# A change to a kernel

A Trainium2 kernel in raw Bass. Each change is traced through the code before it is run; then its result is given, and at the end why.

## The inputs

The reference program's inputs, by name, type and shape:

~~~text
dense_ctx: float32 [1024, 16]
ids: int32 [1024, 39]
tbl_0: float32 [12500, 16]
tbl_1: float32 [125000, 16]
tbl_2: float32 [1250, 16]
tbl_3: float32 [1250, 16]
tbl_4: float32 [12500, 16]
tbl_5: float32 [1000, 16]
tbl_6: float32 [1250, 16]
tbl_7: float32 [12500, 16]
tbl_8: float32 [12500, 16]
tbl_9: float32 [125000, 16]
tbl_10: float32 [1250, 16]
tbl_11: float32 [12500, 16]
tbl_12: float32 [12500, 16]
tbl_13: float32 [125000, 16]
tbl_14: float32 [12500, 16]
tbl_15: float32 [1250, 16]
tbl_16: float32 [1250, 16]
tbl_17: float32 [1250, 16]
tbl_18: float32 [1000, 16]
tbl_19: float32 [1250, 16]
tbl_20: float32 [12500, 16]
tbl_21: float32 [12500, 16]
tbl_22: float32 [125000, 16]
tbl_23: float32 [125000, 16]
tbl_24: float32 [125000, 16]
tbl_25: float32 [1250, 16]
tbl_26: float32 [125000, 16]
tbl_27: float32 [125000, 16]
tbl_28: float32 [125000, 16]
tbl_29: float32 [1250, 16]
tbl_30: float32 [1250, 16]
tbl_31: float32 [1000, 16]
tbl_32: float32 [1250, 16]
tbl_33: float32 [125000, 16]
tbl_34: float32 [12500, 16]
tbl_35: float32 [1000, 16]
tbl_36: float32 [1250, 16]
tbl_37: float32 [12500, 16]
tbl_38: float32 [125000, 16]
W_top1: float32 [272, 512]
b_top1: float32 [512]
W_top2: float32 [512, 256]
b_top2: float32 [256]
W_top3: float32 [256, 1]
L0_rec_W0: float32 [1521, 128]
L0_rec_W1: float32 [4992, 128]
~~~

## The kernel

This version passes the check below.

~~~python
import concourse.bass as bass
from concourse import mybir
from contextlib import ExitStack
BATCH, FIELDS, DIM, CIN = 1024, 39, 16, 128
DENSE, HID1, HID2 = 16, 512, 256
P = 128
PAIR = 2
PAIRS = BATCH // (P * PAIR)
COLS = 512
CHUNK_B = COLS // DIM
TILE_CHUNKS = P // CHUNK_B
CHUNKS = PAIR * TILE_CHUNKS
PAIR_B = PAIR * P
BLOCKS = COLS // P
BLOCK_B = P // DIM
GW = FIELDS + 1
SPLIT = 3
SR = SPLIT * FIELDS
SHIFTS = [(0, 17, 12), (6, 5, 38), (7, 35, 28), (14, 22, 14), (10, 16, 28)]
PRODUCTS = [(0, 1), (0, 2), (1, 2), (0, 3), (1, 3), (1, 4), (2, 4)]
REPS, PRODS = len(SHIFTS), len(PRODUCTS)
KEPT = 3
STEPS = [(1, 0, 1, 0), (2, 0, 2, 1), (3, 0, 2, 3), (4, 1, 2, 5)]
NSTEP = len(STEPS)
STEP_OF = [s for s, (_, _, n, _) in enumerate(STEPS) for _ in range(n)]
PREP, TAIL = 2, 1 + HID1 // P + HID2 // P + 1
def build(nc, ids, tables, sel, ident, block_mask, w0a, w0b, w1, dense_t, wt1, b1, wt2, b2, wt3, out):
    fp32, bf16, i32 = mybir.dt.float32, mybir.dt.bfloat16, mybir.dt.int32
    ALU, ACT = mybir.AluOpType, mybir.ActivationFunctionType
    M1, M2 = HID1 // P, HID2 // P
    ctx = ExitStack()
    with ctx:
        def sb(name, shape, dt=fp32):
            return ctx.enter_context(nc.sbuf_tensor(name, shape, dt))
        def pb(name, shape, dt=fp32):
            return ctx.enter_context(nc.psum_tensor(name, shape, dt))
        def sem(name):
            return ctx.enter_context(nc.semaphore(name))
        ids_all = sb("ids_all", [P, PAIR * PAIRS, FIELDS], i32)
        ids_tile = sb("ids_tile", [P, PAIR, FIELDS], i32)
        emb = sb("emb", [P, PAIR, FIELDS, DIM])
        rest = sb("rest", [P, DIM, FIELDS])
        parts = sb("parts", [P, PAIR, DIM, SPLIT, FIELDS], bf16)
        parts_t = sb("parts_t", [SR, PAIR, P, DIM], bf16)
        kept = sb("kept", [SR, 2, KEPT, COLS])
        prod = sb("prod", [SR, 2, PRODS, COLS])
        x1 = sb("x1", [P, 2, COLS])
        x1_t = sb("x1_t", [P, 2, BLOCKS, CIN])
        emb_diag = sb("emb_diag", [P, 2, BLOCKS, BLOCK_B, GW])
        gram = sb("gram", [P, GW, PAIR_B])
        z12 = sb("z12", [P, 2, PAIR_B])
        dense_sb = sb("dense_sb", [DENSE, PAIR_B])
        h1 = sb("h1", [P, M1, PAIR_B])
        h2 = sb("h2", [P, M2, PAIR_B])
        y_sb = sb("y_sb", [1, PAIR_B])
        sel_f = sb("sel_f", [SR, REPS, SR])
        sel_b = sb("sel_b", [SR, REPS, SR], bf16)
        id_f = sb("id_f", [P, P])
        id_b = sb("id_b", [P, P], bf16)
        mask = sb("mask", [P, BLOCK_B])
        w0 = sb("w0", [SR, PRODS, CIN])
        w0_b = sb("w0_b", [SR, PRODS, CIN])
        w1_sb = sb("w1_sb", [P, FIELDS, CIN])
        wt1_z = sb("wt1_z", [P, 2, HID1])
        wt1_d = sb("wt1_d", [DENSE, HID1])
        b1_sb = sb("b1_sb", [P, M1])
        wt2_sb = sb("wt2_sb", [P, M1, HID2])
        b2_sb = sb("b2_sb", [P, M2])
        wt3_sb = sb("wt3_sb", [P, M2])
        rep_ps = [pb(f"rep_ps{i}", [P, COLS]) for i in range(2)]
        x1_ps = pb("x1_ps", [P, COLS])
        x1_t_ps = pb("x1_t_ps", [P, BLOCKS, CIN])
        emb_t_ps = pb("emb_t_ps", [P, BLOCKS, P])
        gram_ps = [pb(f"gram_ps{i}", [P, COLS]) for i in range(2)]
        misc_ps = pb("misc_ps", [P, 2, PAIR_B])
        parts_ps = misc_ps[:, :, :].rearrange("p a b -> p (a b)").bitcast(bf16)\
            .rearrange("p (d b) -> p d b", b=P)
        HALF_D = DIM // PREP
        ids_loaded, sel_loaded, id_loaded, mask_loaded = (sem(n) for n in (
            "ids_loaded", "sel_loaded", "id_loaded", "mask_loaded"))
        w0_loaded, w1_loaded, top_loaded = sem("w0_loaded"), sem("w1_loaded"), sem("top_loaded")
        dense_loaded, y_stored = sem("dense_loaded"), sem("y_stored")
        ids_copied = sem("ids_copied")
        gathering = sem("gathering")
        gathered = [sem(f"gathered{h}") for h in range(PAIR)]
        sel_ready, w0_ready = sem("sel_ready"), sem("w0_ready")
        diag_ones = sem("diag_ones")
        split_steps = sem("split_steps")
        parts_turned = sem("parts_turned")
        parts_t_ready = sem("parts_t_ready")
        rep_ready = sem("rep_ready")
        rep_copied = sem("rep_copied")
        multiplied = sem("multiplied")
        x1_ready, x1_copied = sem("x1_ready"), sem("x1_copied")
        x1_turned, emb_turned = sem("x1_turned"), sem("emb_turned")
        x1_t_copied, diag_ready = sem("x1_t_copied"), sem("diag_ready")
        gram_ready, gram_copied = sem("gram_ready"), sem("gram_copied")
        tail_ready, tail_copied = sem("tail_ready"), sem("tail_copied")
        block = ctx.enter_context(nc.Block())
        @block.sync
        def _(sp):
            sp.dma_start(ids_all[:, :, :], ids.rearrange("(t p) f -> p t f", p=P)).then_inc(ids_loaded, 16)
            sp.dma_start(id_f[:, :], ident).then_inc(id_loaded, 16)
            sp.dma_start(sel_f[:, :, :], sel).then_inc(sel_loaded, 16)
            sp.dma_start(w0[:, :, :], w0a).then_inc(w0_loaded, 16)
            sp.dma_start(w0_b[:, :, :], w0b).then_inc(w0_loaded, 16)
            sp.dma_start(mask[:, :], block_mask).then_inc(mask_loaded, 16)
            sp.dma_start(w1_sb[:, :, :], w1.rearrange("(m n) o -> n m o", n=CIN)).then_inc(w1_loaded, 16)
            sp.dma_start(wt1_z[:, :, :],
                         wt1[0:2 * P, :].rearrange("(k p) n -> p k n", p=P)).then_inc(top_loaded, 16)
            sp.dma_start(wt1_d[:, :], wt1[2 * P:2 * P + DENSE, :]).then_inc(top_loaded, 16)
            sp.dma_start(wt2_sb[:, :, :], wt2.rearrange("(k p) n -> p k n", p=P)).then_inc(top_loaded, 16)
            sp.dma_start(b1_sb[:, :], b1).then_inc(top_loaded, 16)
            sp.dma_start(b2_sb[:, :], b2).then_inc(top_loaded, 16)
            sp.dma_start(wt3_sb[:, :], wt3).then_inc(top_loaded, 16)
            sp.dma_start(dense_sb[:, :], dense_t[:, 0:PAIR_B]).then_inc(dense_loaded, 16)
            def store(p, pair_slice):
                sp.wait_ge(tail_copied, TAIL * p)
                sp.dma_start(out[pair_slice, :].rearrange("b a -> a b"), y_sb[:, :]).then_inc(y_stored, 16)
                sp.wait_ge(y_stored, 16 * p)
            with sp.Fori(1, PAIRS) as p:
                store(p, bass.ds((p - 1) * PAIR_B, PAIR_B))
                sp.dma_start(dense_sb[:, :], dense_t[:, bass.ds(p * PAIR_B, PAIR_B)]).then_inc(dense_loaded, 16)
            sp.wait_ge(tail_copied, TAIL * PAIRS)
            sp.dma_start(out[(PAIRS - 1) * PAIR_B:, :].rearrange("b a -> a b"), y_sb[:, :]).then_inc(y_stored, 16)
            sp.wait_ge(y_stored, 16 * PAIRS)
        @block.gpsimd
        def _(pool):
            pool.wait_ge(ids_loaded, 16)
            def gather(p, h, first):
                if not first:
                    pool.wait_ge(gathered[h], 16 * FIELDS * p)
                src = ids_all[:, h, :] if first else ids_all[:, bass.ds(p * PAIR + h, 1), :]\
                    .rearrange("p a f -> p (a f)")
                nc.gpsimd.tensor_copy(ids_tile[:, h, :], src).then_inc(ids_copied, 1)
                pool.wait_ge(ids_copied, p * PAIR + h + 1)
                if not first:
                    pool.wait_ge(split_steps, 4 * (p * PAIR - PAIR + h + 1))
                pool.sem_inc(gathering, 1)
                for f in range(FIELDS):
                    pool.indirect_dma_start(emb[:, h, f, :], None, tables[f],
                                            bass.IndirectOffsetOnAxis(ap=ids_tile[:, h, f:f + 1], axis=0)
                                            ).then_inc(gathered[h], 16)
            for h in range(PAIR):
                gather(0, h, True)
            with pool.Fori(1, PAIRS) as p:
                for h in range(PAIR):
                    gather(p, h, False)
        @block.vector
        def _(dve):
            def split(p, h, first):
                base = 4 * (p * PAIR + h)
                dve.wait_ge(gathered[h], 16 * FIELDS * (p + 1))
                if not first:
                    dve.wait_ge(parts_t_ready, PREP * (p * PAIR - PAIR + h + 1))
                e = emb[:, h, :, :].rearrange("p f d -> p d f")
                nc.vector.tensor_copy(parts[:, h, :, 0, :], e).then_inc(split_steps, 1)
                dve.wait_ge(split_steps, base + 1)
                nc.vector.tensor_tensor(rest[:, :, :], e, parts[:, h, :, 0, :], ALU.subtract).then_inc(split_steps, 1)
                dve.wait_ge(split_steps, base + 2)
                nc.vector.tensor_copy(parts[:, h, :, 1, :], rest[:, :, :]).then_inc(split_steps, 1)
                dve.wait_ge(split_steps, base + 3)
                nc.vector.tensor_tensor(parts[:, h, :, 2, :], rest[:, :, :], parts[:, h, :, 1, :],
                                        ALU.subtract).then_inc(split_steps, 1)
            def multiply(k, c, s, reuse):
                r, a, n, i = STEPS[s]
                dve.wait_ge(rep_ready, k * REPS + r + 1)
                dve.wait_ge(rep_copied, k * KEPT + min(r + 1, KEPT))
                if s == 0 and reuse:
                    dve.wait_ge(x1_ready, k - 1)
                o, x = prod[:, c % 2, i:i + n, :], kept[:, c % 2, a:a + n, :]
                y = rep_ps[(c * REPS + r) % 2][0:SR, None, :].broadcast_to([SR, n, COLS])
                nc.vector.tensor_tensor(o, x, y, ALU.mult).then_inc(multiplied, 1)
            def diagonal(k, c, reuse):
                dve.wait_ge(emb_turned, k + 1)
                if reuse:
                    dve.wait_ge(gram_ready, (k - 1) * BLOCKS)
                e = emb_t_ps[:, :, None, 0:FIELDS].broadcast_to([P, BLOCKS, BLOCK_B, FIELDS])
                m = mask[:, None, :, None].broadcast_to([P, BLOCKS, BLOCK_B, FIELDS])
                nc.vector.tensor_tensor(emb_diag[:, c % 2, :, :, 0:FIELDS], e, m, ALU.mult).then_inc(diag_ready, 1)
            def step(p, c, first, last):
                k, more = p * CHUNKS + c, not (last and c == CHUNKS - 1)
                for s in range(NSTEP):
                    if more:
                        multiply(k + 1, c + 1, s, not (first and c == 0))
                    if s == 1:
                        diagonal(k, c, not (first and c <= 1))
                if c == 1:
                    split(p, 1, first)
                if c == 1 + TILE_CHUNKS and not last:
                    split(p + 1, 0, False)
            dve.wait_ge(sel_loaded, 16)
            nc.vector.tensor_copy(sel_b[:, :, :], sel_f[:, :, :]).then_inc(sel_ready, 1)
            dve.wait_ge(id_loaded, 16)
            nc.vector.tensor_copy(id_b[:, :], id_f[:, :]).then_inc(sel_ready, 1)
            dve.wait_ge(mask_loaded, 16)
            for c in range(2):
                nc.vector.tensor_copy(emb_diag[:, c, :, :, FIELDS],
                                      mask[:, None, :].broadcast_to([P, BLOCKS, BLOCK_B])).then_inc(diag_ones, 1)
            dve.wait_ge(w0_loaded, 32)
            nc.vector.tensor_tensor(w0[:, :, :], w0[:, :, :], w0_b[:, :, :], ALU.add).then_inc(w0_ready, 1)
            split(0, 0, True)
            for s in range(NSTEP):
                multiply(0, 0, s, False)
            for c in range(CHUNKS):
                step(0, c, True, False)
            with dve.Fori(1, PAIRS - 1) as p:
                for c in range(CHUNKS):
                    step(p, c, False, False)
            for c in range(CHUNKS):
                step(PAIRS - 1, c, False, True)
        @block.scalar
        def _(act):
            def copy_rep(k, c, r, reuse):
                act.wait_ge(rep_ready, k * REPS + r + 1)
                if reuse and r == 0:
                    act.wait_ge(multiplied, (k - 1) * NSTEP)
                    act.wait_ge(emb_turned, k - 1)
                nc.scalar.copy(kept[:, c % 2, r, :], rep_ps[(c * REPS + r) % 2][0:SR, :]).then_inc(rep_copied, 1)
            def copy_x1(k, c, reuse):
                act.wait_ge(x1_ready, k + 1)
                if reuse:
                    act.wait_ge(x1_turned, k - 1)
                nc.scalar.copy(x1[:, c % 2, :], x1_ps[:, :]).then_inc(x1_copied, 1)
            def copy_x1_t(k, c, reuse):
                act.wait_ge(x1_turned, k + 1)
                if reuse:
                    act.wait_ge(gram_ready, (k - 1) * BLOCKS)
                nc.scalar.copy(x1_t[:, c % 2, :, :], x1_t_ps[:, :, :]).then_inc(x1_t_copied, 1)
            def copy_gram(k, c, q):
                act.wait_ge(gram_ready, k * BLOCKS + q + 1)
                b0 = (c % CHUNKS) * CHUNK_B + q * BLOCK_B
                nc.scalar.copy(gram[:, :, b0:b0 + BLOCK_B],
                               gram_ps[q % 2][:, 0:BLOCK_B * GW].rearrange("p (b m) -> p m b", m=GW)
                               ).then_inc(gram_copied, 1)
            def prep(tile, h, g):
                act.wait_ge(parts_turned, tile * PREP + g + 1)
                nc.scalar.copy(parts_t[:, h, :, g * HALF_D:(g + 1) * HALF_D],
                               parts_ps[0:SR, :, :].rearrange("p d b -> p b d")).then_inc(parts_t_ready, 1)
            def cin2(q):
                act.wait_ge(tail_ready, q * TAIL + 1)
                nc.scalar.copy(z12[:, 0, :], gram[:, FIELDS, :])
                nc.scalar.copy(z12[:, 1, :], misc_ps[:, 0, :]).then_inc(tail_copied, 1)
            def relu(q, dst, bias, n, at):
                for m in range(n):
                    act.wait_ge(tail_ready, q * TAIL + at + m + 1)
                    nc.scalar.activation(dst[:, m, :], misc_ps[:, 0, :], ACT.Relu,
                                         bias=bias[:, m:m + 1]).then_inc(tail_copied, 1)
            def result(q):
                act.wait_ge(tail_ready, (q + 1) * TAIL)
                act.wait_ge(dense_loaded, 16 * (q + 1))
                nc.scalar.copy(y_sb[0:1, :], misc_ps[0:1, 0, :]).then_inc(tail_copied, 1)
            def step(p, c, first, last):
                k, more, back = p * CHUNKS + c, not (last and c == CHUNKS - 1), not (first and c == 0)
                if more:
                    for r in range(KEPT):
                        copy_rep(k + 1, c + 1, r, not (first and c == 0))
                if back:
                    copy_x1_t(k - 1, c + 1, not (first and c <= 2))
                if not first and c == 1:
                    cin2(p - 1)
                if c == 2:
                    for g in range(PREP):
                        prep(p * PAIR + 1, 1, g)
                if not first and c == 3:
                    relu(p - 1, h1, b1_sb, M1, 1)
                if not first and c == 4:
                    relu(p - 1, h2, b2_sb, M2, 1 + M1)
                if not first and c == 5:
                    result(p - 1)
                if not last and c == 6:
                    for g in range(PREP):
                        prep(p * PAIR + 2, 0, g)
                if not first and c == 1:
                    act.wait_ge(tail_copied, (p - 1) * TAIL + 1)
                if back:
                    for q in range(2):
                        copy_gram(k - 1, c + CHUNKS - 1, q)
                copy_x1(k, c, not (first and c <= 1))
                if back:
                    for q in range(2, BLOCKS):
                        copy_gram(k - 1, c + CHUNKS - 1, q)
            act.wait_ge(top_loaded, 6 * 16)
            for g in range(PREP):
                prep(0, 0, g)
            for r in range(KEPT):
                copy_rep(0, 0, r, False)
            for c in range(CHUNKS):
                step(0, c, True, False)
            with act.Fori(1, PAIRS - 1) as p:
                for c in range(CHUNKS):
                    step(p, c, False, False)
            for c in range(CHUNKS):
                step(PAIRS - 1, c, False, True)
            copy_x1_t(PAIRS * CHUNKS - 1, CHUNKS - 1, True)
            for q in range(BLOCKS):
                copy_gram(PAIRS * CHUNKS - 1, CHUNKS - 1, q)
            cin2(PAIRS - 1)
            relu(PAIRS - 1, h1, b1_sb, M1, 1)
            relu(PAIRS - 1, h2, b2_sb, M2, 1 + M1)
            result(PAIRS - 1)
        @block.tensor
        def _(pe):
            def replicate(k, c, r, reuse):
                if r >= 2:
                    pe.wait_ge(rep_copied, k * KEPT + r - 1)
                    if r > 2:
                        pe.wait_ge(multiplied, k * NSTEP + r - 2)
                elif reuse:
                    pe.wait_ge(multiplied, (k - 1) * NSTEP + r + 3)
                b0 = (c % TILE_CHUNKS) * CHUNK_B
                rhs = parts_t[:, (c // TILE_CHUNKS) % PAIR, b0:b0 + CHUNK_B, :].rearrange("p b d -> p (b d)")
                nc.tensor.matmul(rep_ps[(c * REPS + r) % 2][0:SR, :], sel_b[:, r, :], rhs,
                                 start=True, stop=True).then_inc(rep_ready, 1)
            def cin1(k, c, i, reuse):
                if i == 0 and reuse:
                    pe.wait_ge(x1_copied, k)
                if i == 0 or STEP_OF[i] != STEP_OF[i - 1]:
                    pe.wait_ge(multiplied, k * NSTEP + STEP_OF[i] + 1)
                mm = nc.tensor.matmul(x1_ps[:, :], w0[:, i, :], prod[:, c % 2, i, :],
                                      start=(i == 0), stop=(i == PRODS - 1))
                if i == PRODS - 1:
                    mm.then_inc(x1_ready, 1)
            def turn_x1(k, c, reuse):
                pe.wait_ge(x1_copied, k + 1)
                if reuse:
                    pe.wait_ge(x1_t_copied, k)
                for q in range(BLOCKS):
                    mm = nc.tensor.transpose(x1_t_ps[:, q, :], x1[:, c % 2, q * P:(q + 1) * P], id_f[:, :])
                mm.then_inc(x1_turned, 1)
            def turn_emb(k, c, reuse):
                pe.wait_ge(id_loaded, 16)
                pe.wait_ge(rep_copied, k * KEPT + 1)
                if reuse:
                    pe.wait_ge(diag_ready, k)
                for q in range(BLOCKS):
                    mm = nc.tensor.transpose(emb_t_ps[:, q, 0:SR], kept[:, c % 2, 0, q * P:(q + 1) * P],
                                             id_f[0:SR, 0:SR])
                mm.then_inc(emb_turned, 1)
            def gram_block(k, c, q, reuse):
                if q == 0:
                    pe.wait_ge(x1_t_copied, k + 1)
                    pe.wait_ge(diag_ready, k + 1)
                if reuse or q >= 2:
                    pe.wait_ge(gram_copied, k * BLOCKS + q - 1)
                nc.tensor.matmul(gram_ps[q % 2][:, 0:BLOCK_B * GW], x1_t[:, c % 2, q, :],
                                 emb_diag[:, c % 2, q, :, :].rearrange("p b m -> p (b m)"),
                                 start=True, stop=True).then_inc(gram_ready, 1)
            def prep(tile, h, g, after_tail):
                if g == 0:
                    pe.wait_ge(split_steps, 4 * (tile + 1))
                    if after_tail is not None:
                        pe.wait_ge(tail_copied, after_tail)
                else:
                    pe.wait_ge(parts_t_ready, tile * PREP + g)
                for d in range(HALF_D):
                    mm = nc.tensor.transpose(parts_ps[0:SR, d, :],
                                             parts[:, h, g * HALF_D + d, :, :].rearrange("p s f -> p (s f)"), id_b[:, :])
                mm.then_inc(parts_turned, 1)
            def cin2(q):
                pe.wait_ge(gram_copied, (q + 1) * (CHUNKS * BLOCKS))
                for m in range(FIELDS):
                    mm = nc.tensor.matmul(misc_ps[:, 0, :], w1_sb[:, m, :], gram[:, m, :],
                                          start=(m == 0), stop=(m == FIELDS - 1))
                mm.then_inc(tail_ready, 1)
            def top1(q, blocks):
                pe.wait_ge(dense_loaded, 16 * (q + 1))
                for m in blocks:
                    pe.wait_ge(tail_copied, q * TAIL + 1 + m)
                    o, cols = misc_ps[:, 0, :], slice(m * P, (m + 1) * P)
                    nc.tensor.matmul(o, wt1_z[:, 0, cols], z12[:, 0, :], start=True, stop=False)
                    nc.tensor.matmul(o, wt1_z[:, 1, cols], z12[:, 1, :], start=False, stop=False)
                    nc.tensor.matmul(o, wt1_d[:, cols], dense_sb[:, :], start=False, stop=True).then_inc(tail_ready, 1)
            def top2(q, blocks):
                for m in blocks:
                    pe.wait_ge(tail_copied, q * TAIL + 1 + M1 + m)
                    for j in range(M1):
                        mm = nc.tensor.matmul(misc_ps[:, 0, :], wt2_sb[:, j, m * P:(m + 1) * P], h1[:, j, :],
                                              start=(j == 0), stop=(j == M1 - 1))
                    mm.then_inc(tail_ready, 1)
            def top3(q):
                pe.wait_ge(tail_copied, q * TAIL + 1 + M1 + M2)
                for j in range(M2):
                    mm = nc.tensor.matmul(misc_ps[0:1, 0, :], wt3_sb[:, j:j + 1], h2[:, j, :],
                                          start=(j == 0), stop=(j == M2 - 1))
                mm.then_inc(tail_ready, 1)
            def step(p, c, first, last):
                k, more, back = p * CHUNKS + c, not (last and c == CHUNKS - 1), not (first and c == 0)
                for i in range(PRODS):
                    cin1(k, c, i, back)
                    if more and i < REPS:
                        if (c + 1) % TILE_CHUNKS == 0 and i == 0:
                            pe.wait_ge(parts_t_ready, PREP * (p * PAIR + (c + 1) // TILE_CHUNKS + 1))
                        replicate(k + 1, c + 1, i, True)
                    if i == 0:
                        turn_emb(k, c, back)
                    if i == 2 and back:
                        turn_x1(k - 1, c + 1, not (first and c == 1))
                    if i == 3 and c == 1 and not first:
                        pe.wait_ge(parts_t_ready, PREP * (p * PAIR + 1))
                        cin2(p - 1)
                    if i == 1 and c == 3 and not first:
                        pe.wait_ge(parts_t_ready, PREP * (p * PAIR + 2))
                    if 1 <= i <= M1 and c == 3 and not first:
                        top1(p - 1, [i - 1])
                    if i in (2, 4) and c == 4 and not first:
                        top2(p - 1, [i // 2 - 1])
                    if i == 3 and c == 5 and not first:
                        top3(p - 1)
                    if i in (3, 5) and c == 2:
                        prep(p * PAIR + 1, 1, (i - 3) // 2, None if first else (p - 1) * TAIL + 1)
                    if i in (3, 5) and c == 6 and not last:
                        prep(p * PAIR + 2, 0, (i - 3) // 2, None if first else p * TAIL)
                    if i >= PRODS - 2 and back:
                        for q in range(2 * (i - PRODS + 2), 2 * (i - PRODS + 2) + 2):
                            gram_block(k - 1, c + 1, q, not (first and c == 1))
            pe.wait_ge(sel_ready, 2)
            for g in range(PREP):
                prep(0, 0, g, None)
            pe.wait_ge(parts_t_ready, PREP)
            for r in range(REPS):
                replicate(0, 0, r, False)
            pe.wait_ge(w0_ready, 1)
            pe.wait_ge(diag_ones, 2)
            pe.wait_ge(w1_loaded, 16)
            pe.wait_ge(top_loaded, 6 * 16)
            for c in range(CHUNKS):
                step(0, c, True, False)
            with pe.Fori(1, PAIRS - 1) as p:
                for c in range(CHUNKS):
                    step(p, c, False, False)
            for c in range(CHUNKS):
                step(PAIRS - 1, c, False, True)
            k = PAIRS * CHUNKS - 1
            turn_x1(k, CHUNKS - 1, True)
            for q in range(BLOCKS):
                gram_block(k, CHUNKS - 1, q, True)
            pe.wait_ge(tail_copied, (PAIRS - 1) * TAIL)
            cin2(PAIRS - 1)
            top1(PAIRS - 1, range(M1))
            top2(PAIRS - 1, range(M2))
            top3(PAIRS - 1)
def product_layout(np):
    none = FIELDS * FIELDS
    ab = np.full((SR, PRODS), none)
    ba = np.full((SR, PRODS), none)
    seen = set()
    for i, (r, s) in enumerate(PRODUCTS):
        for j in range(3):
            for m in range(FIELDS):
                a, b = (m + SHIFTS[r][j]) % FIELDS, (m + SHIFTS[s][j]) % FIELDS
                if (min(a, b), max(a, b)) in seen:
                    continue
                seen.add((min(a, b), max(a, b)))
                ab[j * FIELDS + m, i] = a * FIELDS + b
                if a != b:
                    ba[j * FIELDS + m, i] = b * FIELDS + a
    assert len(seen) == FIELDS * (FIELDS + 1) // 2
    return ab, ba
def kernel(**inputs):
    import numpy as np
    import concourse.bacc as bacc
    from concourse.bass_utils import run_bass_kernel_spmd
    nc = bacc.Bacc("TRN2", target_bir_lowering=False, num_devices=1)
    sel = np.zeros((SR, REPS, SR), np.float32)
    for r, shifts in enumerate(SHIFTS):
        for j in range(3):
            for m in range(FIELDS):
                for part in range(SPLIT):
                    sel[part * FIELDS + (m + shifts[j]) % FIELDS, r, j * FIELDS + m] = 1.0
    ident = np.eye(P, dtype=np.float32)
    block_mask = np.zeros((P, BLOCK_B), np.float32)
    for b in range(BLOCK_B):
        block_mask[b * DIM:(b + 1) * DIM, b] = 1.0
    w0 = np.concatenate([inputs["L0_rec_W0"], np.zeros((1, CIN), np.float32)])
    ab, ba = product_layout(np)
    arrays = {
        "ids": np.ascontiguousarray(inputs["ids"]),
        **{f"tbl_{f}": np.ascontiguousarray(inputs[f"tbl_{f}"]) for f in range(FIELDS)},
        "sel": sel, "ident": ident, "block_mask": block_mask,
        "w0a": w0[ab], "w0b": w0[ba],
        "w1": np.ascontiguousarray(inputs["L0_rec_W1"]),
        "dense_t": np.ascontiguousarray(inputs["dense_ctx"].T),
        "wt1": np.ascontiguousarray(inputs["W_top1"]),
        "b1": np.ascontiguousarray(inputs["b_top1"].reshape(-1, P).T),
        "wt2": np.ascontiguousarray(inputs["W_top2"]),
        "b2": np.ascontiguousarray(inputs["b_top2"].reshape(-1, P).T),
        "wt3": np.ascontiguousarray(inputs["W_top3"].reshape(-1, P).T),
    }
    ap = {n: nc.dram_tensor(n, a.shape, mybir.dt.from_np(a.dtype), kind="ExternalInput").ap()
          for n, a in arrays.items()}
    out = nc.dram_tensor("y", (BATCH, 1), mybir.dt.float32, kind="ExternalOutput").ap()
    build(nc, ap["ids"], [ap[f"tbl_{f}"] for f in range(FIELDS)], ap["sel"], ap["ident"], ap["block_mask"],
          ap["w0a"], ap["w0b"], ap["w1"], ap["dense_t"], ap["wt1"], ap["b1"], ap["wt2"], ap["b2"], ap["wt3"], out)
    return run_bass_kernel_spmd(nc, [arrays], core_ids=[0]).results[0]["y"]
~~~

## The check

Each version is built for the chip and then run in the instruction-level simulator with its race detector on. The run must end, and the outputs must be finite and agree with the reference within bounds. A version can fail by a data race, a semaphore race, a deadlock, NaN or inf, wrong values, a read of memory that it has not written, or a refusal by the build. The simulator fills memory that was never written with NaN and refuses most reads of bytes that still belong to an earlier tile. The race detector takes semaphore waits and drains, with what follows from them, as order. Queue order serves between TensorE's matmuls and transposes, except in the row-tile case below; on another engine it does not order a compute instruction's write after an earlier compute instruction's read, whatever the distance. It also counts as data races, when nothing orders them, two engines on one PSUM bank and 32-partition quadrant, reads included; two matmuls from different row tiles of one tiling mode into one bank and quadrant; and two Pool instructions in which different Q7 cores both read or both write the same 16 partitions, the cores being counted from each operand's start partition. A wait on an engine's compute instruction covers its earlier compute instructions. Most reads of SBUF or PSUM bytes last written under another tensor's name are refused, padding included.

## Change 1, to the kernel above

~~~diff
--- before.py
+++ after.py
@@ -20,12 +20,11 @@
 PRODUCTS = [(0, 1), (0, 2), (1, 2), (0, 3), (1, 3), (1, 4), (2, 4)]
 REPS, PRODS = len(SHIFTS), len(PRODUCTS)
 KEPT = 3
-STEPS = [(1, 0, 1, 0), (2, 0, 2, 1), (3, 0, 2, 3), (4, 1, 2, 5)]
-NSTEP = len(STEPS)
-STEP_OF = [s for s, (_, _, n, _) in enumerate(STEPS) for _ in range(n)]
+USED_BY = [sum(s <= r for _, s in PRODUCTS) for r in range(REPS)]
+ORDER = ["P0", "P1", "L0", "L1", "P2", "P3", "L2", "L3", "P4", "P5", "L4", "P6", "L5", "L6"]
 PREP, TAIL = 2, 1 + HID1 // P + HID2 // P + 1
 def build(nc, ids, tables, sel, ident, block_mask, w0a, w0b, w1, dense_t, wt1, b1, wt2, b2, wt3, out):
-    fp32, bf16, i32 = mybir.dt.float32, mybir.dt.bfloat16, mybir.dt.int32
+    fp32, fp32r, bf16, i32 = mybir.dt.float32, mybir.dt.float32r, mybir.dt.bfloat16, mybir.dt.int32
     ALU, ACT = mybir.AluOpType, mybir.ActivationFunctionType
     M1, M2 = HID1 // P, HID2 // P
     ctx = ExitStack()
@@ -43,23 +42,27 @@
         parts = sb("parts", [P, PAIR, DIM, SPLIT, FIELDS], bf16)
         parts_t = sb("parts_t", [SR, PAIR, P, DIM], bf16)
         kept = sb("kept", [SR, 2, KEPT, COLS])
-        prod = sb("prod", [SR, 2, PRODS, COLS])
+        prod_hi = sb("prod_hi", [SR, 2, PRODS, COLS], fp32r)
+        prod_lo = sb("prod_lo", [SR, 2, PRODS, COLS], fp32r)
         x1 = sb("x1", [P, 2, COLS])
         x1_t = sb("x1_t", [P, 2, BLOCKS, CIN])
         emb_diag = sb("emb_diag", [P, 2, BLOCKS, BLOCK_B, GW])
         gram = sb("gram", [P, GW, PAIR_B])
         z12 = sb("z12", [P, 2, PAIR_B])
+        staging = gram[0:SR, :, :].rearrange("p m b -> p (m b)")
+        w0 = staging[:, 0:PRODS * CIN].rearrange("p (i o) -> p i o", o=CIN)
+        w0_b = staging[:, PRODS * CIN:2 * PRODS * CIN].rearrange("p (i o) -> p i o", o=CIN)
+        sel_f = staging[:, 2 * PRODS * CIN:2 * PRODS * CIN + REPS * SR].rearrange("p (r j) -> p r j", j=SR)
         dense_sb = sb("dense_sb", [DENSE, PAIR_B])
         h1 = sb("h1", [P, M1, PAIR_B])
         h2 = sb("h2", [P, M2, PAIR_B])
         y_sb = sb("y_sb", [1, PAIR_B])
-        sel_f = sb("sel_f", [SR, REPS, SR])
         sel_b = sb("sel_b", [SR, REPS, SR], bf16)
         id_f = sb("id_f", [P, P])
         id_b = sb("id_b", [P, P], bf16)
         mask = sb("mask", [P, BLOCK_B])
-        w0 = sb("w0", [SR, PRODS, CIN])
-        w0_b = sb("w0_b", [SR, PRODS, CIN])
+        w0_hi = sb("w0_hi", [SR, PRODS, CIN], fp32r)
+        w0_lo = sb("w0_lo", [SR, PRODS, CIN], fp32r)
         w1_sb = sb("w1_sb", [P, FIELDS, CIN])
         wt1_z = sb("wt1_z", [P, 2, HID1])
         wt1_d = sb("wt1_d", [DENSE, HID1])
@@ -68,12 +71,14 @@
         b2_sb = sb("b2_sb", [P, M2])
         wt3_sb = sb("wt3_sb", [P, M2])
         rep_ps = [pb(f"rep_ps{i}", [P, COLS]) for i in range(2)]
+        prod_ps = [pb(f"prod_ps{i}", [P, COLS]) for i in range(2)]
         x1_ps = pb("x1_ps", [P, COLS])
         x1_t_ps = pb("x1_t_ps", [P, BLOCKS, CIN])
-        emb_t_ps = pb("emb_t_ps", [P, BLOCKS, P])
-        gram_ps = [pb(f"gram_ps{i}", [P, COLS]) for i in range(2)]
-        misc_ps = pb("misc_ps", [P, 2, PAIR_B])
-        parts_ps = misc_ps[:, :, :].rearrange("p a b -> p (a b)").bitcast(bf16)\
+        gram_ps = pb("gram_ps", [P, COLS])
+        misc_ps = pb("misc_ps", [P, COLS])
+        emb_t_ps = misc_ps[:, 0:BLOCKS * P].rearrange("p (q r) -> p q r", r=P)
+        tail_ps = misc_ps[:, 0:PAIR_B]
+        parts_ps = misc_ps[:, :].bitcast(bf16)\
             .rearrange("p (d b) -> p d b", b=P)
         HALF_D = DIM // PREP
         ids_loaded, sel_loaded, id_loaded, mask_loaded = (sem(n) for n in (
@@ -90,7 +95,8 @@
         parts_t_ready = sem("parts_t_ready")
         rep_ready = sem("rep_ready")
         rep_copied = sem("rep_copied")
-        multiplied = sem("multiplied")
+        prod_ready = sem("prod_ready")
+        hi_ready, lo_ready = sem("hi_ready"), sem("lo_ready")
         x1_ready, x1_copied = sem("x1_ready"), sem("x1_copied")
         x1_turned, emb_turned = sem("x1_turned"), sem("emb_turned")
         x1_t_copied, diag_ready = sem("x1_t_copied"), sem("diag_ready")
@@ -162,15 +168,19 @@
                 dve.wait_ge(split_steps, base + 3)
                 nc.vector.tensor_tensor(parts[:, h, :, 2, :], rest[:, :, :], parts[:, h, :, 1, :],
                                         ALU.subtract).then_inc(split_steps, 1)
-            def multiply(k, c, s, reuse):
-                r, a, n, i = STEPS[s]
-                dve.wait_ge(rep_ready, k * REPS + r + 1)
-                dve.wait_ge(rep_copied, k * KEPT + min(r + 1, KEPT))
-                if s == 0 and reuse:
-                    dve.wait_ge(x1_ready, k - 1)
-                o, x = prod[:, c % 2, i:i + n, :], kept[:, c % 2, a:a + n, :]
-                y = rep_ps[(c * REPS + r) % 2][0:SR, None, :].broadcast_to([SR, n, COLS])
-                nc.vector.tensor_tensor(o, x, y, ALU.mult).then_inc(multiplied, 1)
+            def multiply(k, c, i, reuse):
+                a, r = PRODUCTS[i]
+                if i == 0 or PRODUCTS[i - 1][1] != r:
+                    dve.wait_ge(rep_ready, k * REPS + r + 1)
+                    dve.wait_ge(rep_copied, k * KEPT + min(r + 1, KEPT))
+                if reuse or i >= 2:
+                    dve.wait_ge(lo_ready, k * PRODS + i - 1)
+                nc.vector.tensor_tensor(prod_ps[(c + i) % 2][0:SR, :], kept[:, c % 2, a, :],
+                                        rep_ps[(c * REPS + r) % 2][0:SR, :], ALU.mult).then_inc(prod_ready, 1)
+            def low_part(k, c, i):
+                dve.wait_ge(hi_ready, k * PRODS + i + 1)
+                nc.vector.tensor_tensor(prod_lo[:, c % 2, i, :], prod_ps[(c + i) % 2][0:SR, :],
+                                        prod_hi[:, c % 2, i, :].bitcast(fp32), ALU.subtract).then_inc(lo_ready, 1)
             def diagonal(k, c, reuse):
                 dve.wait_ge(emb_turned, k + 1)
                 if reuse:
@@ -178,12 +188,17 @@
                 e = emb_t_ps[:, :, None, 0:FIELDS].broadcast_to([P, BLOCKS, BLOCK_B, FIELDS])
                 m = mask[:, None, :, None].broadcast_to([P, BLOCKS, BLOCK_B, FIELDS])
                 nc.vector.tensor_tensor(emb_diag[:, c % 2, :, :, 0:FIELDS], e, m, ALU.mult).then_inc(diag_ready, 1)
+            def part(k, c, what, reuse):
+                if what[0] == "P":
+                    multiply(k, c, int(what[1]), reuse)
+                else:
+                    low_part(k, c, int(what[1]))
             def step(p, c, first, last):
                 k, more = p * CHUNKS + c, not (last and c == CHUNKS - 1)
-                for s in range(NSTEP):
+                for n, what in enumerate(ORDER):
                     if more:
-                        multiply(k + 1, c + 1, s, not (first and c == 0))
-                    if s == 1:
+                        part(k + 1, c + 1, what, True)
+                    if n == 3:
                         diagonal(k, c, not (first and c <= 1))
                 if c == 1:
                     split(p, 1, first)
@@ -199,9 +214,14 @@
                                       mask[:, None, :].broadcast_to([P, BLOCKS, BLOCK_B])).then_inc(diag_ones, 1)
             dve.wait_ge(w0_loaded, 32)
             nc.vector.tensor_tensor(w0[:, :, :], w0[:, :, :], w0_b[:, :, :], ALU.add).then_inc(w0_ready, 1)
+            dve.wait_ge(w0_ready, 1)
+            nc.vector.tensor_copy(w0_hi[:, :, :], w0[:, :, :]).then_inc(w0_ready, 1)
+            dve.wait_ge(w0_ready, 2)
+            nc.vector.tensor_tensor(w0_lo[:, :, :], w0[:, :, :], w0_hi[:, :, :].bitcast(fp32),
+                                    ALU.subtract).then_inc(w0_ready, 1)
             split(0, 0, True)
-            for s in range(NSTEP):
-                multiply(0, 0, s, False)
+            for what in ORDER:
+                part(0, 0, what, False)
             for c in range(CHUNKS):
                 step(0, c, True, False)
             with dve.Fori(1, PAIRS - 1) as p:
@@ -214,9 +234,14 @@
             def copy_rep(k, c, r, reuse):
                 act.wait_ge(rep_ready, k * REPS + r + 1)
                 if reuse and r == 0:
-                    act.wait_ge(multiplied, (k - 1) * NSTEP)
+                    act.wait_ge(prod_ready, (k - 1) * PRODS)
                     act.wait_ge(emb_turned, k - 1)
                 nc.scalar.copy(kept[:, c % 2, r, :], rep_ps[(c * REPS + r) % 2][0:SR, :]).then_inc(rep_copied, 1)
+            def high_part(k, c, i, reuse):
+                act.wait_ge(prod_ready, k * PRODS + i + 1)
+                if i == 0 and reuse:
+                    act.wait_ge(x1_ready, k - 1)
+                nc.scalar.copy(prod_hi[:, c % 2, i, :], prod_ps[(c + i) % 2][0:SR, :]).then_inc(hi_ready, 1)
             def copy_x1(k, c, reuse):
                 act.wait_ge(x1_ready, k + 1)
                 if reuse:
@@ -231,7 +256,7 @@
                 act.wait_ge(gram_ready, k * BLOCKS + q + 1)
                 b0 = (c % CHUNKS) * CHUNK_B + q * BLOCK_B
                 nc.scalar.copy(gram[:, :, b0:b0 + BLOCK_B],
-                               gram_ps[q % 2][:, 0:BLOCK_B * GW].rearrange("p (b m) -> p m b", m=GW)
+                               gram_ps[:, 0:BLOCK_B * GW].rearrange("p (b m) -> p m b", m=GW)
                                ).then_inc(gram_copied, 1)
             def prep(tile, h, g):
                 act.wait_ge(parts_turned, tile * PREP + g + 1)
@@ -240,51 +265,72 @@
             def cin2(q):
                 act.wait_ge(tail_ready, q * TAIL + 1)
                 nc.scalar.copy(z12[:, 0, :], gram[:, FIELDS, :])
-                nc.scalar.copy(z12[:, 1, :], misc_ps[:, 0, :]).then_inc(tail_copied, 1)
-            def relu(q, dst, bias, n, at):
-                for m in range(n):
+                nc.scalar.copy(z12[:, 1, :], tail_ps).then_inc(tail_copied, 1)
+            def relu(q, dst, bias, blocks, at):
+                for m in blocks:
                     act.wait_ge(tail_ready, q * TAIL + at + m + 1)
-                    nc.scalar.activation(dst[:, m, :], misc_ps[:, 0, :], ACT.Relu,
+                    nc.scalar.activation(dst[:, m, :], tail_ps, ACT.Relu,
                                          bias=bias[:, m:m + 1]).then_inc(tail_copied, 1)
             def result(q):
                 act.wait_ge(tail_ready, (q + 1) * TAIL)
                 act.wait_ge(dense_loaded, 16 * (q + 1))
-                nc.scalar.copy(y_sb[0:1, :], misc_ps[0:1, 0, :]).then_inc(tail_copied, 1)
+                nc.scalar.copy(y_sb[0:1, :], misc_ps[0:1, 0:PAIR_B]).then_inc(tail_copied, 1)
             def step(p, c, first, last):
                 k, more, back = p * CHUNKS + c, not (last and c == CHUNKS - 1), not (first and c == 0)
+                reuse = not (first and c == 0)
+                def high(*products):
+                    for i in products if more else ():
+                        high_part(k + 1, c + 1, i, reuse)
                 if more:
                     for r in range(KEPT):
-                        copy_rep(k + 1, c + 1, r, not (first and c == 0))
+                        copy_rep(k + 1, c + 1, r, reuse)
+                high(0, 1)
                 if back:
                     copy_x1_t(k - 1, c + 1, not (first and c <= 2))
+                high(2)
                 if not first and c == 1:
                     cin2(p - 1)
+                    act.wait_ge(tail_copied, (p - 1) * TAIL + 1)
                 if c == 2:
-                    for g in range(PREP):
-                        prep(p * PAIR + 1, 1, g)
+                    prep(p * PAIR + 1, 1, 0)
+                if not last and c == 6:
+                    prep(p * PAIR + 2, 0, 0)
                 if not first and c == 3:
-                    relu(p - 1, h1, b1_sb, M1, 1)
+                    relu(p - 1, h1, b1_sb, [0, 1], 1)
                 if not first and c == 4:
-                    relu(p - 1, h2, b2_sb, M2, 1 + M1)
+                    relu(p - 1, h2, b2_sb, [0], 1 + M1)
+                high(3)
+                if back:
+                    copy_gram(k - 1, c + CHUNKS - 1, 0)
+                high(4)
+                if not first and c == 3:
+                    relu(p - 1, h1, b1_sb, [2], 1)
                 if not first and c == 5:
                     result(p - 1)
+                if back:
+                    copy_gram(k - 1, c + CHUNKS - 1, 1)
+                if not first and c == 3:
+                    relu(p - 1, h1, b1_sb, [3], 1)
+                if not first and c == 4:
+                    relu(p - 1, h2, b2_sb, [1], 1 + M1)
+                high(5)
+                if back:
+                    copy_gram(k - 1, c + CHUNKS - 1, 2)
+                if c == 2:
+                    prep(p * PAIR + 1, 1, 1)
                 if not last and c == 6:
-                    for g in range(PREP):
-                        prep(p * PAIR + 2, 0, g)
-                if not first and c == 1:
-                    act.wait_ge(tail_copied, (p - 1) * TAIL + 1)
+                    prep(p * PAIR + 2, 0, 1)
+                copy_x1(k, c, not (first and c <= 1))
+                high(6)
                 if back:
-                    for q in range(2):
-                        copy_gram(k - 1, c + CHUNKS - 1, q)
-                copy_x1(k, c, not (first and c <= 1))
-                if back:
-                    for q in range(2, BLOCKS):
-                        copy_gram(k - 1, c + CHUNKS - 1, q)
+                    copy_gram(k - 1, c + CHUNKS - 1, 3)
             act.wait_ge(top_loaded, 6 * 16)
             for g in range(PREP):
                 prep(0, 0, g)
             for r in range(KEPT):
                 copy_rep(0, 0, r, False)
+            for i in range(PRODS):
+                high_part(0, 0, i, False)
             for c in range(CHUNKS):
                 step(0, c, True, False)
             with act.Fori(1, PAIRS - 1) as p:
@@ -296,8 +342,8 @@
             for q in range(BLOCKS):
                 copy_gram(PAIRS * CHUNKS - 1, CHUNKS - 1, q)
             cin2(PAIRS - 1)
-            relu(PAIRS - 1, h1, b1_sb, M1, 1)
-            relu(PAIRS - 1, h2, b2_sb, M2, 1 + M1)
+            relu(PAIRS - 1, h1, b1_sb, range(M1), 1)
+            relu(PAIRS - 1, h2, b2_sb, range(M2), 1 + M1)
             result(PAIRS - 1)
         @block.tensor
         def _(pe):
@@ -305,9 +351,9 @@
                 if r >= 2:
                     pe.wait_ge(rep_copied, k * KEPT + r - 1)
                     if r > 2:
-                        pe.wait_ge(multiplied, k * NSTEP + r - 2)
+                        pe.wait_ge(prod_ready, k * PRODS + USED_BY[r - 2])
                 elif reuse:
-                    pe.wait_ge(multiplied, (k - 1) * NSTEP + r + 3)
+                    pe.wait_ge(prod_ready, (k - 1) * PRODS + USED_BY[r + 3])
                 b0 = (c % TILE_CHUNKS) * CHUNK_B
                 rhs = parts_t[:, (c // TILE_CHUNKS) % PAIR, b0:b0 + CHUNK_B, :].rearrange("p b d -> p (b d)")
                 nc.tensor.matmul(rep_ps[(c * REPS + r) % 2][0:SR, :], sel_b[:, r, :], rhs,
@@ -315,10 +361,11 @@
             def cin1(k, c, i, reuse):
                 if i == 0 and reuse:
                     pe.wait_ge(x1_copied, k)
-                if i == 0 or STEP_OF[i] != STEP_OF[i - 1]:
-                    pe.wait_ge(multiplied, k * NSTEP + STEP_OF[i] + 1)
-                mm = nc.tensor.matmul(x1_ps[:, :], w0[:, i, :], prod[:, c % 2, i, :],
-                                      start=(i == 0), stop=(i == PRODS - 1))
+                pe.wait_ge(lo_ready, k * PRODS + i + 1)
+                hi, lo = prod_hi[:, c % 2, i, :], prod_lo[:, c % 2, i, :]
+                nc.tensor.matmul(x1_ps[:, :], w0_hi[:, i, :], hi, start=(i == 0), stop=False)
+                nc.tensor.matmul(x1_ps[:, :], w0_hi[:, i, :], lo, start=False, stop=False)
+                mm = nc.tensor.matmul(x1_ps[:, :], w0_lo[:, i, :], hi, start=False, stop=(i == PRODS - 1))
                 if i == PRODS - 1:
                     mm.then_inc(x1_ready, 1)
             def turn_x1(k, c, reuse):
@@ -341,16 +388,14 @@
                 if q == 0:
                     pe.wait_ge(x1_t_copied, k + 1)
                     pe.wait_ge(diag_ready, k + 1)
-                if reuse or q >= 2:
-                    pe.wait_ge(gram_copied, k * BLOCKS + q - 1)
-                nc.tensor.matmul(gram_ps[q % 2][:, 0:BLOCK_B * GW], x1_t[:, c % 2, q, :],
+                if reuse or q >= 1:
+                    pe.wait_ge(gram_copied, k * BLOCKS + q)
+                nc.tensor.matmul(gram_ps[:, 0:BLOCK_B * GW], x1_t[:, c % 2, q, :],
                                  emb_diag[:, c % 2, q, :, :].rearrange("p b m -> p (b m)"),
                                  start=True, stop=True).then_inc(gram_ready, 1)
-            def prep(tile, h, g, after_tail):
+            def prep(tile, h, g):
                 if g == 0:
                     pe.wait_ge(split_steps, 4 * (tile + 1))
-                    if after_tail is not None:
-                        pe.wait_ge(tail_copied, after_tail)
                 else:
                     pe.wait_ge(parts_t_ready, tile * PREP + g)
                 for d in range(HALF_D):
@@ -360,14 +405,14 @@
             def cin2(q):
                 pe.wait_ge(gram_copied, (q + 1) * (CHUNKS * BLOCKS))
                 for m in range(FIELDS):
-                    mm = nc.tensor.matmul(misc_ps[:, 0, :], w1_sb[:, m, :], gram[:, m, :],
+                    mm = nc.tensor.matmul(tail_ps, w1_sb[:, m, :], gram[:, m, :],
                                           start=(m == 0), stop=(m == FIELDS - 1))
                 mm.then_inc(tail_ready, 1)
             def top1(q, blocks):
                 pe.wait_ge(dense_loaded, 16 * (q + 1))
                 for m in blocks:
                     pe.wait_ge(tail_copied, q * TAIL + 1 + m)
-                    o, cols = misc_ps[:, 0, :], slice(m * P, (m + 1) * P)
+                    o, cols = tail_ps, slice(m * P, (m + 1) * P)
                     nc.tensor.matmul(o, wt1_z[:, 0, cols], z12[:, 0, :], start=True, stop=False)
                     nc.tensor.matmul(o, wt1_z[:, 1, cols], z12[:, 1, :], start=False, stop=False)
                     nc.tensor.matmul(o, wt1_d[:, cols], dense_sb[:, :], start=False, stop=True).then_inc(tail_ready, 1)
@@ -375,13 +420,13 @@
                 for m in blocks:
                     pe.wait_ge(tail_copied, q * TAIL + 1 + M1 + m)
                     for j in range(M1):
-                        mm = nc.tensor.matmul(misc_ps[:, 0, :], wt2_sb[:, j, m * P:(m + 1) * P], h1[:, j, :],
+                        mm = nc.tensor.matmul(tail_ps, wt2_sb[:, j, m * P:(m + 1) * P], h1[:, j, :],
                                               start=(j == 0), stop=(j == M1 - 1))
                     mm.then_inc(tail_ready, 1)
             def top3(q):
                 pe.wait_ge(tail_copied, q * TAIL + 1 + M1 + M2)
                 for j in range(M2):
-                    mm = nc.tensor.matmul(misc_ps[0:1, 0, :], wt3_sb[:, j:j + 1], h2[:, j, :],
+                    mm = nc.tensor.matmul(misc_ps[0:1, 0:PAIR_B], wt3_sb[:, j:j + 1], h2[:, j, :],
                                           start=(j == 0), stop=(j == M2 - 1))
                 mm.then_inc(tail_ready, 1)
             def step(p, c, first, last):
@@ -393,34 +438,38 @@
                             pe.wait_ge(parts_t_ready, PREP * (p * PAIR + (c + 1) // TILE_CHUNKS + 1))
                         replicate(k + 1, c + 1, i, True)
                     if i == 0:
+                        if c == 3:
+                            pe.wait_ge(parts_t_ready, PREP * (p * PAIR + 2))
+                        elif c == 7 and not last:
+                            pe.wait_ge(parts_t_ready, PREP * (p * PAIR + 3))
+                        elif not first and c in (2, 4, 5, 6):
+                            pe.wait_ge(tail_copied, (p - 1) * TAIL + {2: 1, 4: 1 + M1, 5: 1 + M1 + M2, 6: TAIL}[c])
                         turn_emb(k, c, back)
                     if i == 2 and back:
                         turn_x1(k - 1, c + 1, not (first and c == 1))
+                    if i == 1 and (c == 2 or (c in (1, 3, 4, 5) and not first) or (c == 6 and not last)):
+                        pe.wait_ge(diag_ready, k + 1)
                     if i == 3 and c == 1 and not first:
-                        pe.wait_ge(parts_t_ready, PREP * (p * PAIR + 1))
                         cin2(p - 1)
-                    if i == 1 and c == 3 and not first:
-                        pe.wait_ge(parts_t_ready, PREP * (p * PAIR + 2))
                     if 1 <= i <= M1 and c == 3 and not first:
                         top1(p - 1, [i - 1])
                     if i in (2, 4) and c == 4 and not first:
                         top2(p - 1, [i // 2 - 1])
                     if i == 3 and c == 5 and not first:
                         top3(p - 1)
-                    if i in (3, 5) and c == 2:
-                        prep(p * PAIR + 1, 1, (i - 3) // 2, None if first else (p - 1) * TAIL + 1)
-                    if i in (3, 5) and c == 6 and not last:
-                        prep(p * PAIR + 2, 0, (i - 3) // 2, None if first else p * TAIL)
-                    if i >= PRODS - 2 and back:
-                        for q in range(2 * (i - PRODS + 2), 2 * (i - PRODS + 2) + 2):
-                            gram_block(k - 1, c + 1, q, not (first and c == 1))
+                    if i in (2, 5) and c == 2:
+                        prep(p * PAIR + 1, 1, (i - 2) // 3)
+                    if i in (2, 5) and c == 6 and not last:
+                        prep(p * PAIR + 2, 0, (i - 2) // 3)
+                    if i >= PRODS - BLOCKS and back:
+                        gram_block(k - 1, c + 1, i - PRODS + BLOCKS, not (first and c == 1))
             pe.wait_ge(sel_ready, 2)
             for g in range(PREP):
-                prep(0, 0, g, None)
+                prep(0, 0, g)
             pe.wait_ge(parts_t_ready, PREP)
             for r in range(REPS):
                 replicate(0, 0, r, False)
-            pe.wait_ge(w0_ready, 1)
+            pe.wait_ge(w0_ready, 3)
             pe.wait_ge(diag_ones, 2)
             pe.wait_ge(w1_loaded, 16)
             pe.wait_ge(top_loaded, 6 * 16)
~~~

### Trace

1. The diff, hunk by hunk.
 - Constants: `STEPS`, `NSTEP` and `STEP_OF` go; `USED_BY` and `ORDER` arrive.
 - SBUF: `prod` becomes `prod_hi` and `prod_lo` (fp32r); `w0`, `w0_b` and `sel_f` become views of `gram`; `w0_hi` and `w0_lo` are new.
 - PSUM: two `prod_ps` banks; `gram_ps` single; `misc_ps` holds `emb_t_ps`, `tail_ps` and `parts_ps`.
 - Semaphores: `multiplied` becomes `prod_ready`, `hi_ready`, `lo_ready`.
 - DVE: `multiply` per product into `prod_ps`, `low_part`, `ORDER` walk, `diagonal` after `n == 3`, w0 split.
 - ACT: `high_part`, reordered `step`, gram copies from one bank.
 - PE: three matmuls per product, new waits in `turn_emb`'s neighbourhood, `diag_ready` wait at `i == 1`, moved `prep` and `gram_block`.

2. Staging in `gram`. Each partition holds 40·256 = 10240 fp32. The views end at 2·896 + 5·117 = 2377, so they fit, and all lie under the name `gram`. Could ACT's first `copy_gram` overwrite w0 before DVE has read it? That copy waits on `gram_ready`, which PE raises only after `pe.wait_ge(w0_ready, 3)`, and the third increment comes from the last DVE reader; the `sel_f` read is earlier on DVE. This place is closed.

3. PSUM count. rep 2, prod 2, x1 1, x1_t 1, gram 1, misc 1 make 8 banks of 2 KiB, exactly the eight that the Trainium skill's PSUM page gives. `multiply` takes `kept` from SBUF and `rep_ps` from PSUM; `low_part` takes one PSUM input too. The same page allows at most one PSUM tensor input to a VectorE instruction, and both outputs are 4-byte. Legal.

4. `prod_ps` reuse. Product n = 7k+i uses bank (c+i)%2, and since 7 is odd and CHUNKS is 8 this is the parity of n. `dve.wait_ge(lo_ready, k * PRODS + i - 1)` demands that n−2 is done. For k=0, i=2 that is 1, raised by L0, which stands before P2 in `ORDER`. P6 waits for L4, also ahead of it. ACT's read of a bank is covered since `low_part` waits for `hi_ready`. No conflict and no self-block.

5. `rep_ps` reuse. `USED_BY` is [0, 1, 3, 5, 7]. r=3 replaces r=1 and waits `prod_ready` 7k+1 (P0); r=4 replaces r=2 and waits 7k+3; the next chunk's r=0 waits 5 of the former chunk and r=1 waits 7. These match the products with s of 1, 2, 3 and 4.

6. `prod_hi`/`prod_lo` reuse. ACT at i=0 waits `x1_ready, k - 1`, so chunk k−2 has been consumed by PE; DVE's write of lo comes after `hi_ready` and inherits that. PE waits on `lo_ready`, which follows `hi_ready`. Ordered.

7. Progress through chunk 0 and 1. In the prologue PE replicates r=0..4 of chunk 0; ACT copies three and runs `high_part` 0..6; DVE walks `ORDER`. No wait depends on a later item. In step 0 PE does cin1(0,i) and replicate(1,i). DVE's P0(1) needs r=1, P1(1) needs r=2, both issued by i=2, and the `diag_ready` wait at `i == 1` is not taken for c=0. Diagonal(0) then runs. In step 1 with first true, the clause `c in (1, 3, 4, 5) and not first` is false, so again no wait. ACT's copies of gram alternate with gram_block at i=3..6, each waiting one earlier copy. Step 1 finishes, with diagonal(1) giving `diag_ready` = 2.

8. Step 2, first pass, k=2. The new line is `if i == 1 and (c == 2 or ...): pe.wait_ge(diag_ready, k + 1)`. It asks for `diag_ready` ≥ 3. Is diagonal(2) able to run by then? On DVE, step 2 runs `part(3, 3, what, True)` for n=0..3, which are P0, P1, L0, L1, and only then `diagonal(2, 2, ...)`.

9. What P1 of chunk 3 needs. `PRODUCTS[1]` is (0, 2), so r=2, and `PRODUCTS[0][1]` is 1, so the wait is executed: `rep_ready` ≥ 3·5 + 2 + 1 = 18. PE raises `rep_ready` once per replicate. Chunks 0, 1 and 2 give 15. In step 2, i=0 issues replicate(3, 0) and i=1 issues replicate(3, 1): total 17. The 18th is replicate(3, 2), in the trip i=2.

10. Could the position inside the trip help? In trip i=1 the body goes cin1, replicate(3, 1), the skipped `i == 0` and `i == 2` tests, then the `diag_ready` wait. Replicate with r=2 lies in the following trip of the same PE queue. PE is therefore held at `diag_ready` 3, which only diagonal(2) can raise, and DVE is held at `rep_ready` 18, which only PE can raise. No other queue increments either semaphore. ACT stops as well: copy_rep(3, 3, 2) waits for the same 18.

11. Does the old order explain the gap? There, diagonal also followed the multiply that needs r=2, but PE had no `diag_ready` wait so early; the earliest was in turn_emb of the next chunk (`diag_ready, k`) and gram_block. So the new wait is what closes the cycle.

12. Remaining places, briefly. In the shared `misc_ps`, turn_emb(0) follows `parts_t_ready` ≥ 2, and turn_emb(1) waits `diag_ready` 1, so nothing collides before step 2. fp32r operands appear on both sides of each cin1 matmul and are written by converting copies or subtracts; the Trainium skill does not say more on their build rules.

13. Weighing. The early accesses are ordered, while the cycle between `diag_ready` 3 and `rep_ready` 18 is fixed by program order on two queues and met on every schedule at chunk 2 of the first pair. A hang is forecast, ahead of any numeric result.

Verdict before the run: it deadlocks (chance of passing: 3 in 100).

### Result

The version deadlocked.

~~~text
DeadlockException: Deadlock detected!
simulate(): machine quiescent with 6 timeline(s) still parked — deadlock:
  Core 0: DVE waits for PE, PE waits for DVE.
  The program has branches, so an instruction said to be still to come may never run.
  Core 0: DVE is stuck at I-761 (EventSemaphore, just before kernel.py:178): rep_ready (Sem119) is 17 and must be >= 18. PE I-3438 (Matmult, kernel.py:359) would add 1, but comes 4 instructions after I-3433, where PE is stuck; 102 more instructions would add to it.
  Core 0: PE is stuck at I-3433 (EventSemaphore, just before kernel.py:366): diag_ready (Sem129) is 2 and must be >= 3. DVE I-769 (TensorTensor, kernel.py:190) would add 1, but comes 5 instructions after I-761, where DVE is stuck; 21 more instructions would add to it.
  Core 0: ACT is stuck at I-2055 (TensorCopy, kernel.py:239): rep_ready (Sem119) is 17 and must be >= 18. PE I-3438 (Matmult, kernel.py:359) would add 1, but comes 4 instructions after I-3433, where PE is stuck; 102 more instructions would add to it.
  Core 0: PL is stuck at I-362 (EventSemaphore, just before kernel.py:147): split_steps (Sem116) is 8 and must be >= 12. DVE I-913 (TensorCopy, kernel.py:163) would add 1, but comes 79 instructions after I-761, where DVE is stuck; 15 more instructions would add to it.
  Core 0: SP is stuck at I-5518 (FusedRegOps, just before kernel.py:125): tail_copied (Sem133) is 0 and must be >= 8. ACT I-2409 (TensorCopy, kernel.py:268) would add 1, but comes 175 instructions after I-2055, where ACT is stuck; 23 more instructions would add to it.
~~~

## Trying a fix

Step 10 found this cycle. DVE's stop at `rep_ready` 17 of 18 is P1 of chunk 3; PE's at `diag_ready` 2 of 3 is its `i == 1` wait. A repair must put `diagonal` before P1, which keeps PE's guard of `misc_ps`; `if n == 3:` is the fault.

~~~diff
--- before.py
+++ after.py
@@ -199,5 +199,5 @@
                     if more:
                         part(k + 1, c + 1, what, True)
-                    if n == 3:
+                    if n == 0:
                         diagonal(k, c, not (first and c <= 1))
                 if c == 1:
~~~

With `n == 0`, `diagonal` follows P0, which needs only r=1 of the next chunk; PE issues that replicate and `turn_emb` before its `diag_ready` wait. Recounted, `prep` at c of 2 and 6, the tail at c of 1 to 5 and the single `gram_ps` bank also progress, with every bank access still guarded. Later chunks and the precision of the fp32r halves have not yet been seen in a finished run, so some risk remains. Chance of passing: 85 in 100.

The patched version passed the check.

The run confirms that diagonal at `n == 0` ends the hang and that later chunks and values pass; it was not run on a chip. The one line cures the fault and gives up only P1, L0 and L1 running ahead of `diagonal`. "must put `diagonal` before P1" is too strong: PE's wait could follow the r = 2 replicate, with `top1` moved back, untested. "needs only r=1" omits ACT's copies of r = 0 and 1.

## Why change 1 failed

The rule that decides the case is program order on two queues: a wait cannot be met if the increment it needs lies behind another wait that only a later instruction of the waiting queue can satisfy. The original kernel also ran the multiply with r = 2 before `diagonal`, but between the replicates its PE waited only for the earlier chunk's diagonal, in `turn_emb`, because `emb_t_ps` had its own bank. A chip would hang too: the cycle is in the code's semaphores, and the Trainium skill's page on debugging hangs names an unsatisfiable set of waits as a cause.

The trace in hindsight. The forecast was right, and steps 8 to 10 decided it. Recounted: `USED_BY` is [0, 1, 3, 5, 7], and the staging ends at 1792 + 585 = 2377 of 10240. The patch does not touch the staging views, the `prod_ps` reuse or the fp32r operands, so the pass of the patched version shows that the check accepts the places closed in steps 2 to 6 and the fp32r operands left open in step 12.

To carry over. When a change brings a new semaphore wait into the middle of an engine's queue, list what the awaited engine must first receive from this queue, directly or through another engine, and check that each of those increments is issued before the wait.
